# Rework of the half-precision split, the column-sum fold, and the PE warm-up placement around the graph layer

A Trainium2 kernel in raw Bass, reviewed for correctness before it was run.

## The reference

~~~python
import numpy as np
import jax
import jax.numpy as jnp
def _softmax(x, axis=-1):
    return jax.nn.softmax(x, axis=axis)
def _gelu(x):
    return jax.nn.gelu(x, approximate=True)
def _silu(x):
    return jax.nn.silu(x)
def _sigmoid(x):
    return jax.nn.sigmoid(x)
def _layernorm(x, axis=-1, eps=1e-05):
    m = jnp.mean(x, axis=axis, keepdims=True)
    v = jnp.var(x, axis=axis, keepdims=True)
    return (x - m) / jnp.sqrt(v + eps)
def _scatter_add(tgt, idx, src, axis=0):
    return tgt.at[idx].add(src)
def _segment_sum(src, seg, n):
    return jax.ops.segment_sum(src, seg, n)
kernel_name = 'mk_conv_preact_d4_conv_nchw256_r4_035449'
def setup_inputs(seed: int=0):
    np.random.seed(seed)
    _w = jnp.asarray
    def _rec_inputs():
        import jax
        import jax.numpy as jnp
        _gk = jax.random.key(seed)
        x = -0.0003929 + 0.9999 * jax.random.normal(jax.random.fold_in(_gk, 1), (16, 64, 16, 16), jnp.float32)
        return x
    x = _rec_inputs()
    def _L0_conv_setup():
        import jax, jax.numpy as jnp
        import numpy as np
        def conv1x1(x, w, b):
            return jnp.einsum('bchw,oc->bohw', x, w) + b[None, :, None, None]
        def dwconv(x, w):
            return jax.lax.conv_general_dilated(x, w, window_strides=(1, 1), padding='SAME', dimension_numbers=('NCHW', 'OIHW', 'NCHW'), feature_group_count=x.shape[1])
        key = jax.random.key(seed)
        ks = jax.random.split(key, 14)
        B, C, H, W = (16, 64, 16, 16)
        OC = C // 16
        WSCALE = 0.05
        r = lambda k, shape: jax.random.normal(k, shape, dtype=jnp.float32) * WSCALE
        return {'x': jax.random.normal(ks[0], (B, C, H, W), dtype=jnp.float32), 'conv_w': r(ks[1], (C + 4, C)), 'conv_b': r(ks[2], (C + 4,)), 'fw3': r(ks[3], (C, 1, 3, 3)), 'fw5': r(ks[4], (C, 1, 5, 5)), 'fw7': r(ks[5], (C, 1, 7, 7)), 'key_w': r(ks[6], (1, C)), 'key_b': r(ks[7], (1,)), 'v1_w': r(ks[8], (OC, C)), 'v1_b': r(ks[9], (OC,)), 'ln_w': jnp.ones((OC,), dtype=jnp.float32), 'ln_b': jnp.zeros((OC,), dtype=jnp.float32), 'v2_w': r(ks[10], (C, OC)), 'v2_b': r(ks[11], (C,))}
    _L0_conv_all = _L0_conv_setup()
    _L0_conv_in = {k: v for k, v in _L0_conv_all.items() if k in ('conv_w', 'conv_b', 'fw3', 'fw5', 'fw7', 'key_w', 'key_b', 'v1_w', 'v1_b', 'ln_w', 'ln_b', 'v2_w', 'v2_b')}
    del _L0_conv_all
    def _L1_conv_setup():
        import jax, jax.numpy as jnp
        import numpy as np
        C = 64
        G = 8
        K = 9
        DWK = 3
        OFFSET_SCALE = 1.0
        N, H, W = (8, 16, 16)
        key = jax.random.key(seed)
        ks = jax.random.split(key, 6)
        def init(k, shape, fan):
            return jax.random.normal(k, shape, jnp.float32) * fan ** (-0.5)
        return {'x': jax.random.normal(ks[0], (N, C, H, W), jnp.float32), 'dw_w': init(ks[1], (C, 1, DWK, DWK), DWK * DWK), 'dw_b': jnp.zeros((C,), jnp.float32), 'om_w': init(ks[2], (G * K * 3, C), C) * 0.01, 'om_b': jnp.zeros((G * K * 3,), jnp.float32), 'vp_w': init(ks[3], (C, C), C), 'vp_b': jnp.zeros((C,), jnp.float32), 'op_w': init(ks[4], (C, C), C)}
    _L1_conv_all = _L1_conv_setup()
    _L1_conv_in = {k: v for k, v in _L1_conv_all.items() if k in ('dw_w', 'dw_b', 'om_w', 'om_b', 'vp_w', 'vp_b', 'op_w')}
    del _L1_conv_all
    def _L2_conv_setup():
        import jax, jax.numpy as jnp
        import numpy as np
        B, C, H, W = (2, 64, 16, 16)
        EPS = 1e-08
        key = jax.random.key(seed)
        x = jax.random.normal(key, (B, C, H, W), dtype=jnp.float32)
        return {'x': x}
    _L2_conv_all = _L2_conv_setup()
    _L2_conv_in = {k: v for k, v in _L2_conv_all.items() if k in ()}
    del _L2_conv_all
    def _L3_conv_setup():
        import jax, jax.numpy as jnp
        import numpy as np
        from functools import partial
        B, C_IN, C_OUT, K, H, W = (32, 64, 64, 3, 56, 56)
        STRIDE, PAD = (1, 1)
        @jax.custom_vjp
        def sign_ste(x):
            return jnp.where(x > 0, 1.0, -1.0).astype(x.dtype)
        def _sign_fwd(x):
            return (sign_ste(x), x)
        def _sign_bwd(x, g):
            return (g * (jnp.abs(x) <= 1).astype(g.dtype),)
        sign_ste.defvjp(_sign_fwd, _sign_bwd)
        key = jax.random.key(seed)
        k_x, k_w = jax.random.split(key)
        x = jax.random.normal(k_x, (B, C_IN, H, W), dtype=jnp.float32)
        fan_in = C_IN * K * K
        bound = 1.0 / np.sqrt(fan_in)
        weight = jax.random.uniform(k_w, (C_OUT, C_IN, K, K), dtype=jnp.float32, minval=-bound, maxval=bound)
        alpha = jnp.zeros((C_IN, 1, 1), dtype=jnp.float32)
        return {'x': x, 'alpha': alpha, 'weight': weight}
    _L3_conv_all = _L3_conv_setup()
    _L3_conv_in = {k: v for k, v in _L3_conv_all.items() if k in ('alpha', 'weight')}
    del _L3_conv_all
    return {'x': x, 'L0_conv_conv_w': _L0_conv_in['conv_w'], 'L0_conv_conv_b': _L0_conv_in['conv_b'], 'L0_conv_fw3': _L0_conv_in['fw3'], 'L0_conv_fw5': _L0_conv_in['fw5'], 'L0_conv_fw7': _L0_conv_in['fw7'], 'L0_conv_key_w': _L0_conv_in['key_w'], 'L0_conv_key_b': _L0_conv_in['key_b'], 'L0_conv_v1_w': _L0_conv_in['v1_w'], 'L0_conv_v1_b': _L0_conv_in['v1_b'], 'L0_conv_ln_w': _L0_conv_in['ln_w'], 'L0_conv_ln_b': _L0_conv_in['ln_b'], 'L0_conv_v2_w': _L0_conv_in['v2_w'], 'L0_conv_v2_b': _L0_conv_in['v2_b'], 'L1_conv_dw_w': _L1_conv_in['dw_w'], 'L1_conv_dw_b': _L1_conv_in['dw_b'], 'L1_conv_om_w': _L1_conv_in['om_w'], 'L1_conv_om_b': _L1_conv_in['om_b'], 'L1_conv_vp_w': _L1_conv_in['vp_w'], 'L1_conv_vp_b': _L1_conv_in['vp_b'], 'L1_conv_op_w': _L1_conv_in['op_w'], 'L3_conv_alpha': _L3_conv_in['alpha'], 'L3_conv_weight': _L3_conv_in['weight']}
def reference(x, L0_conv_conv_w, L0_conv_conv_b, L0_conv_fw3, L0_conv_fw5, L0_conv_fw7, L0_conv_key_w, L0_conv_key_b, L0_conv_v1_w, L0_conv_v1_b, L0_conv_ln_w, L0_conv_ln_b, L0_conv_v2_w, L0_conv_v2_b, L1_conv_dw_w, L1_conv_dw_b, L1_conv_om_w, L1_conv_om_b, L1_conv_vp_w, L1_conv_vp_b, L1_conv_op_w, L3_conv_alpha, L3_conv_weight):
    import jax
    import jax.numpy as jnp
    def _L0_conv_ref(x, conv_w, conv_b, fw3, fw5, fw7, key_w, key_b, v1_w, v1_b, ln_w, ln_b, v2_w, v2_b):
        import jax, jax.numpy as jnp
        import numpy as np
        def conv1x1(x, w, b):
            return jnp.einsum('bchw,oc->bohw', x, w) + b[None, :, None, None]
        def dwconv(x, w):
            return jax.lax.conv_general_dilated(x, w, window_strides=(1, 1), padding='SAME', dimension_numbers=('NCHW', 'OIHW', 'NCHW'), feature_group_count=x.shape[1])
        B, C, H, W = x.shape
        t = conv1x1(x, conv_w, conv_b)
        ctx, gates = (t[:, :C], t[:, C:])
        ctx_all = jnp.zeros_like(ctx)
        for l, fw in enumerate((fw3, fw5, fw7)):
            ctx = jax.nn.gelu(dwconv(ctx, fw), approximate=False)
            ctx_all = ctx_all + ctx * gates[:, l:l + 1]
        ctx_global = jnp.mean(ctx, axis=(2, 3), keepdims=True)
        ctx_all = ctx_all + ctx_global * gates[:, 3:4]
        k = conv1x1(ctx_all, key_w, key_b).reshape(B, H * W)
        k = jax.nn.softmax(k, axis=1)
        q = ctx_all.reshape(B, C, H * W)
        qk = jnp.einsum('bcn,bn->bc', q, k)[:, :, None, None]
        v = conv1x1(qk, v1_w, v1_b)
        mu = jnp.mean(v, axis=(1, 2, 3), keepdims=True)
        var = jnp.var(v, axis=(1, 2, 3), keepdims=True)
        v = (v - mu) * jax.lax.rsqrt(var + 1e-05)
        v = v * ln_w[None, :, None, None] + ln_b[None, :, None, None]
        v = jax.nn.relu(v)
        v = conv1x1(v, v2_w, v2_b)
        return ctx_all + v
    def _L1_conv_ref(x, dw_w, dw_b, om_w, om_b, vp_w, vp_b, op_w):
        import jax, jax.numpy as jnp
        import numpy as np
        C = 64
        G = 8
        K = 9
        DWK = 3
        OFFSET_SCALE = 1.0
        N, H, W = (8, 16, 16)
        n, c, h, w = x.shape
        cg = c // G
        L = h * w
        xf = x.transpose(0, 2, 3, 1).reshape(n, L, c)
        value = (xf @ vp_w.T + vp_b).reshape(n, L, G, cg)
        om_in = jax.lax.conv_general_dilated(x, dw_w, (1, 1), 'SAME', feature_group_count=c, dimension_numbers=('NCHW', 'OIHW', 'NCHW')) + dw_b[None, :, None, None]
        om = om_in.transpose(0, 2, 3, 1).reshape(n, L, c) @ om_w.T + om_b
        om = om.reshape(n, h, w, G, K * 3)
        off = om[..., :2 * K].reshape(n, h, w, G, K, 2) * OFFSET_SCALE
        mask = om[..., 2 * K:]
        d = jnp.arange(-1, 2, dtype=jnp.float32)
        dy, dx = jnp.meshgrid(d, d, indexing='ij')
        base = jnp.stack([dy.ravel(), dx.ravel()], -1)
        py = jnp.arange(h, dtype=jnp.float32).reshape(1, h, 1, 1, 1) + base[:, 0].reshape(1, 1, 1, 1, K) + off[..., 0]
        px = jnp.arange(w, dtype=jnp.float32).reshape(1, 1, w, 1, 1) + base[:, 1].reshape(1, 1, 1, 1, K) + off[..., 1]
        y0 = jnp.floor(py)
        x0 = jnp.floor(px)
        ty = py - y0
        tx = px - x0
        y0i = y0.astype(jnp.int32)
        x0i = x0.astype(jnp.int32)
        def gather(yi, xi, wgt):
            valid = (yi >= 0) & (yi < h) & (xi >= 0) & (xi < w)
            idx = jnp.clip(yi, 0, h - 1) * w + jnp.clip(xi, 0, w - 1)
            idx = idx.transpose(0, 1, 2, 4, 3).reshape(n, L * K, G)[..., None]
            g = jnp.take_along_axis(value, idx, axis=1)
            g = g.reshape(n, h, w, K, G, cg).transpose(0, 1, 2, 4, 3, 5)
            return g * (wgt * valid)[..., None]
        sampled = gather(y0i, x0i, (1 - ty) * (1 - tx)) + gather(y0i, x0i + 1, (1 - ty) * tx) + gather(y0i + 1, x0i, ty * (1 - tx)) + gather(y0i + 1, x0i + 1, ty * tx)
        out = jnp.einsum('nhwgk,nhwgkc->nhwgc', mask, sampled)
        out = out.reshape(n, L, c) @ op_w.T
        return out.reshape(n, h, w, c).transpose(0, 3, 1, 2)
    def _L2_conv_ref(x):
        import jax, jax.numpy as jnp
        import numpy as np
        B, C, H, W = (2, 64, 16, 16)
        EPS = 1e-08
        Bs, Cs, Hs, Ws = x.shape
        N = Bs * Hs * Ws
        X = x.reshape(Cs, N).T
        b, h, w = jnp.meshgrid(jnp.arange(Bs), jnp.arange(Hs), jnp.arange(Ws), indexing='ij')
        cb, ch, cw = (b.ravel(), h.ravel(), w.ravel())
        dist = jnp.abs(cb[:, None] - cb[None, :]) + jnp.abs(ch[:, None] - ch[None, :]) + jnp.abs(cw[:, None] - cw[None, :])
        A = (dist == 1).astype(X.dtype) + jnp.eye(N, dtype=X.dtype)
        nrm = jnp.maximum(jnp.sqrt(jnp.sum(X * X, axis=1)), EPS)
        sim = X @ X.T / (nrm[:, None] * nrm[None, :])
        m = (A + sim) * 0.5
        d = jnp.exp(jnp.diagonal(m) - jax.nn.logsumexp(m, axis=1))
        out = jax.nn.relu(X * d[:, None])
        return out.reshape(Bs, Cs, Hs, Ws)
    def _L3_conv_ref(x, alpha, weight):
        import jax, jax.numpy as jnp
        import numpy as np
        from functools import partial
        B, C_IN, C_OUT, K, H, W = (32, 64, 64, 3, 56, 56)
        STRIDE, PAD = (1, 1)
        @jax.custom_vjp
        def sign_ste(x):
            return jnp.where(x > 0, 1.0, -1.0).astype(x.dtype)
        def _sign_fwd(x):
            return (sign_ste(x), x)
        def _sign_bwd(x, g):
            return (g * (jnp.abs(x) <= 1).astype(g.dtype),)
        sign_ste.defvjp(_sign_fwd, _sign_bwd)
        a_bin = sign_ste(x - alpha[None])
        w_bin = sign_ste(weight)
        out = jax.lax.conv_general_dilated(a_bin, w_bin, window_strides=(STRIDE, STRIDE), padding=((PAD, PAD), (PAD, PAD)), dimension_numbers=('NCHW', 'OIHW', 'NCHW'))
        return out
    def _gn(v, G=32, eps=1e-05):
        B_, C_, H_, W_ = v.shape
        g = v.reshape(B_, G, C_ // G, H_, W_)
        m = jnp.mean(g, axis=(2, 3, 4), keepdims=True)
        s = jnp.var(g, axis=(2, 3, 4), keepdims=True)
        return ((g - m) / jnp.sqrt(s + eps)).reshape(v.shape)
    def _ln_c(v, eps=1e-06):
        m = jnp.mean(v, axis=1, keepdims=True)
        s = jnp.var(v, axis=1, keepdims=True)
        return (v - m) / jnp.sqrt(s + eps)
    def _ln_t(v, eps=1e-05):
        m = jnp.mean(v, axis=-1, keepdims=True)
        s = jnp.var(v, axis=-1, keepdims=True)
        return (v - m) / jnp.sqrt(s + eps)
    def _to_tokens(v):
        B_, C_, H_, W_ = v.shape
        return v.reshape(B_, C_, H_ * W_).transpose(0, 2, 1)
    def _from_tokens(t, like):
        B_, C_, H_, W_ = like.shape
        return t.transpose(0, 2, 1).reshape(B_, C_, H_, W_)
    x = x + _L0_conv_ref(_gn(x), L0_conv_conv_w, L0_conv_conv_b, L0_conv_fw3, L0_conv_fw5, L0_conv_fw7, L0_conv_key_w, L0_conv_key_b, L0_conv_v1_w, L0_conv_v1_b, L0_conv_ln_w, L0_conv_ln_b, L0_conv_v2_w, L0_conv_v2_b)
    x = x + _L1_conv_ref(_gn(x), L1_conv_dw_w, L1_conv_dw_b, L1_conv_om_w, L1_conv_om_b, L1_conv_vp_w, L1_conv_vp_b, L1_conv_op_w)
    x = x + _L2_conv_ref(_gn(x))
    x = x + _L3_conv_ref(_gn(x), L3_conv_alpha, L3_conv_weight)
    return x
_drawn_inputs = setup_inputs
def setup_inputs(seed=0):
    import zlib
    import numpy as np
    out = dict(_drawn_inputs(seed))
    spreads = {'L0_conv_ln_w': (1.0, 0.2),
     'L0_conv_ln_b': (0.0, 0.1),
     'L1_conv_dw_b': (0.0, 0.1),
     'L1_conv_om_b': (0.0, 0.1),
     'L1_conv_vp_b': (0.0, 0.1),
     'L3_conv_alpha': (0.0, 0.1)}
    factors = {'L0_conv_fw7': 4.393, 'L0_conv_key_w': 53.319, 'L0_conv_v1_w': 2.883}
    for name, (base, spread) in spreads.items():
        noise = np.random.default_rng([zlib.crc32(name.encode()), seed]).standard_normal(out[name].shape)
        drawn = base * np.exp(spread * noise) if base else spread * noise
        out[name] = jnp.asarray(drawn.astype(out[name].dtype))
    for name, factor in factors.items():
        out[name] = (out[name] * factor).astype(out[name].dtype)
    return out
~~~

## The kernel before

This version passed the check below.

Parts that the change does not touch are left out, as marked.

~~~python
from contextlib import ExitStack
import concourse.bass as bass
from concourse import mybir
F32 = mybir.dt.float32
F16 = mybir.dt.float16
BF16 = mybir.dt.bfloat16
I32 = mybir.dt.int32
ALU = mybir.AluOpType
ACT = mybir.ActivationFunctionType
AX = mybir.AxisListType
B, C, HW, PX = 16, 64, 16, 256
P = 128
FULL = B * C * PX // P
NQ, N4 = 4, 4
G, C4, C2 = 8, 4, 2
TAPS = 9
MAPS = 27
NODE_BLOCKS = 32
REACH = 16
ARENA = 34816
SPLIT = 256.0
GN_EPS = 1e-5
SX_V1, SX_V2B, SX_DWB, SX_KEY, SX_N = 0, 32, 40, 48, 56
def bass_preact_convs(nc, x, toep3, toep5, toep7, toepd, pw0, pw1, pw2, bias_n, small_x, key_b,
                      row_n, v2_w, alpha, sign_w, out, upto=99):
    scratch_hat = nc.dram_tensor("scratch_hat", (B * C * PX,), F32, kind="Internal").ap()
    scratch_x2 = nc.dram_tensor("scratch_x2", (B * C * PX,), F32, kind="Internal").ap()
    scratch_x3 = nc.dram_tensor("scratch_x3", (B * C * PX,), F32, kind="Internal").ap()
    ctx = ExitStack()
    with ctx:
        def sb(name, cols, dt=F32):
            return ctx.enter_context(nc.sbuf_tensor(name, [P, cols], dt))[:, :]
# ... lines 33 to 38 left out
        def sem(name):
            if name not in sems:
                sems[name] = ctx.enter_context(nc.semaphore(name))
# ... lines 42 to 86 left out
        SLOT = PX + HW
# ... lines 88 to 111 left out
        RING, PRODUCTS = len(ring), 48
        A = sb("A", 3 * PX)
# ... lines 114 to 117 left out
        X64 = cut(0, 4096)
        XT, xx = cut(4096, 2048), cut(6144, 2048)
        sq = cut(8192, 2048)
        hm = cut(10240, 4096).bitcast(F16)
        wraw, wsgn = cut(12400, TAPS * P), cut(13600, 576).bitcast(BF16)
        HM = cut(14336, 2048).bitcast(F16)
        HH = cut(16384, 3072).bitcast(F16)
        MM = cut(19456, 3072).bitcast(F16)
        colacc = cut(22528, 48 * P)
        E = [cut(28672, 2048), cut(30720, 2048), cut(32768, 2048), cut(6144, 2048)]
        x2R = omN[0]
        xh2 = dN
        n2, rs = small[:, 0:32], small[:, 32:64]
        rowsum, row16, Ssum, dexp = small[:, 64:96], small[:, 96:128], small[:, 128:160], small[:, 160:192]
        rsS, simii = small[:, 192:224], small[:, 224:256]
        colsum = small[:, 300:332]
        o2, x3R = cut(0, 2048), cut(2048, 2048)
# ... lines 135 to 141 left out
        ps = ctx.enter_context(nc.psum_tensor("ps", [P, 4096], F32))[:, :]
# ... lines 143 to 147 left out
        CONV_BANKS = 7
# ... lines 149 to 155 left out
        W = TAPS * PX
# ... lines 157 to 160 left out
        def slow_vector(dve):
# ... lines 162 to 177 left out
            with dve.Fori(0, HW) as r:
                dve.tensor_scalar(hxS, PXc, xprime[:, 0:1], None, ALU.subtract)
                settle()
                dve.scalar_tensor_tensor(out=hxS, in0=hxS, scalar=-1.0, in1=hxS, op0=ALU.mult, op1=ALU.min)
# ... lines 182 to 186 left out
                with dve.Fori(0, HW) as s:
                    ys = ytile[:, bass.ds(s * HW, PX)]
                    for k in range(TAPS):
                        dve.tensor_tensor(out=hyS[:, k * PX:(k + 1) * PX], in0=PY[:, k * PX:(k + 1) * PX], in1=ys,
                                          op=ALU.subtract)
                    settle()
                    dve.scalar_tensor_tensor(out=hyS, in0=hyS, scalar=-1.0, in1=hyS, op0=ALU.mult, op1=ALU.min)
# ... lines 194 to 234 left out
        def _(sp):
# ... lines 236 to 260 left out
            if upto < 3:
                return
            sp.wait_ge(sem("x2_ready"), 4)
            for c4 in range(C4):
                sp.dma_start(nat(scratch_x2, c4), quad(xs, c4)).then_inc(sem("x2_out"), 16)
# ... lines 266 to 289 left out
        def _(pool):
# ... lines 291 to 361 left out
            pool.wait_ge(sem("window_done"), 1)
            pool.memset(colacc[:, 0:REACH * P], 0.0).then_inc(sem("col_near"), 1)
            pool.memset(colacc[:, REACH * P:48 * P], 0.0).then_inc(sem("col_far"), 1)
            pool.wait_ge(sem("turn_done"), 12)
            pool.memset(wraw, 0.0).then_inc(sem("wraw_zero"), 1)
# ... lines 367 to 370 left out
            for b2 in range(2):
                link(pool.memset(view(wsgn, 64 * (1 - b2), [(P, TAPS), (1, 64)], 64 * b2, 64), 0.0))
                pool.tensor_scalar(view(wsgn, 64 * b2, [(P, TAPS), (1, 64)], 64 * b2, 64),
                                   view(wraw, 64 * b2, [(P, TAPS), (1, 64)], 64 * b2, 64), 2.0, None,
                                   ALU.subtract).then_inc(sem("wsgn"), 1)
            pool.wait_ge(sem("wsgn"), 2)
            pool.memset(apad, 0.0).then_inc(sem("apad_zero"), 1)
        @block.scalar
        def _(act):
# ... lines 380 to 436 left out
            W = TAPS * PX
            def sizes(dst, src, n, turned):
                act.wait_ge(sem("maps_turned"), turned)
                act.activation(dst[:, W:W + n], omX[:, src:src + n], ACT.Abs).then_inc(sem("sizes"), 1)
            def go_beyond(col, dst, n):
                act.wait_ge(sem("sizes"), col + 1)
                act.activation(beyond[:, 0:n], dst[:, W:W + n], ACT.Relu, bias=minus_one[:, :],
                               accum_out=over[:, col:col + 1]).then_inc(sem("over"), 1)
            def hats_x(ky, n, sides):
                act.wait_ge(sem("over"), 3 if ky == 0 else 4)
                for dx in range(3):
                    def taps(t, c):
                        return view(t, c + (3 * ky + dx) * PX, [(3 * PX, n), (1, PX)])
                    ins = act.activation(taps(hx, W), taps(hx, W), ACT.Identity, scale=nvalid[:, dx + 1:dx + 2],
                                         bias=valid[:, dx + 1:dx + 2])
                    if sides:
                        act.activation(taps(hx, 0), taps(omX, 2 * W), ACT.Relu, scale=nvalid[:, dx:dx + 1])
                        ins = act.activation(taps(hx, 2 * W), taps(omX, 2 * W), ACT.Relu, scale=valid[:, dx + 2:dx + 3])
                ins.then_inc(sem("hats_x"), 1)
            evacuate(0, 0)
            evacuate(0, 1)
            evacuate(1, 0)
            sizes(hy, 0, 8 * PX, 4)
            evacuate(1, 1)
            go_beyond(0, hy, 8 * PX)
            evacuate(2, 0)
            sizes(hy[:, 8 * PX:], 8 * PX, PX, 8)
            go_beyond(1, hy[:, 8 * PX:], PX)
            evacuate(2, 1)
            evacuate(3, 0)
            sizes(hx, 2 * W, 6 * PX, 12)
            evacuate(3, 1)
            go_beyond(2, hx, 6 * PX)
            hats_x(0, 2, False)
            sizes(hx[:, 6 * PX:], 2 * W + 6 * PX, 3 * PX, 16)
            go_beyond(3, hx[:, 6 * PX:], 3 * PX)
            hats_x(2, 1, True)
            if upto < 3:
                return
            root(rstd[:, 0:4], view(mv, 1, [(2, 4)]))
            act.wait_ge(sem("xhat2"), 4)
            for c4 in range(C4):
                act.dma_start(nat(scratch_hat, c4), quad(xh2, c4)).then_inc(sem("hat_out"), 16)
            act.wait_ge(sem("hat_out"), 64)
            for h in range(2):
                act.dma_start(view(X64, h * 2048, [(1, 2048)], 0, 64),
                              dram(scratch_hat, h * 2048, [(4096, 64), (1, 2048)])).then_inc(sem(f"X64_in{h}"), 16)
            for q in range(4):
                act.wait_ge(sem("xt_done"), q + 1)
                act.activation(sq[:, q * 512:(q + 1) * 512], bank(q), ACT.Square).then_inc(sem("sq"), 1)
            for q in range(4):
                if q == 2:
                    root(rs, n2, add_eps=False)
                act.activation(XT[:, q * 512:(q + 1) * 512], bank(q), ACT.Copy).then_inc(sem("xt"), 1)
            for q in range(4):
                act.wait_ge(sem("xx"), q + 1)
                act.activation(view(hm, q * 2048 + 64, [(256, 8), (1, 64)]), view(xx, q * 512, [(64, 8), (1, 64)]),
                               ACT.Copy).then_inc(sem("h_copy"), 1)
                act.wait_ge(sem("m_half"), q + 1)
                act.activation(view(hm, q * 2048 + 192, [(256, 8), (1, 64)]), view(hm, q * 2048 + 128, [(256, 8), (1, 64)]),
                               ACT.Copy).then_inc(sem("m_copy"), 1)
            for q in range(4):
                act.wait_ge(sem("turn_done"), 3 * q + 2)
                act.activation(HM[:, q * 1024:(q + 1) * 1024], turned(q, 1), ACT.Copy).then_inc(sem("HM"), 1)
            def span_exp(i, k):
                act.wait_ge(sem("span_done"), i + 1)
                act.activation(E[k], ps[:, (k % 2) * 2048:(k % 2 + 1) * 2048], ACT.Exp, scale=0.5 / SPLIT ** 2,
                               accum_out=rowsum[:, bass.ds(i, 1)]).then_inc(sem("exp_done"), 1)
            for i in range(4):
                span_exp(i, i)
            with act.Fori(1, NODE_BLOCKS // 4) as it:
                for k in range(4):
                    act.wait_ge(sem("col_near"), 4 * it + k - 2)
                    span_exp(4 * it + k, k)
            for t in range(2):
                act.wait_ge(sem("col_near"), NODE_BLOCKS - 2 + t)
                act.wait_ge(sem("far_done"), t + 1)
                act.activation(E[t], ps[:, t * 2048:(t + 1) * 2048], ACT.Exp, scale=0.5 / SPLIT ** 2).then_inc(sem("exp_done"), 1)
            act.wait_ge(sem("simii"), 1)
            act.activation(dexp, simii, ACT.Exp, scale=0.5, bias=half[:, :]).then_inc(sem("dexp"), 1)
            act.wait_ge(sem("table"), 3)
            load_table(ACT.Sqrt)
            if upto < 4:
                return
            for h in (1, 0):
                act.wait_ge(sem(f"x3_out{h}"), 16)
                act.dma_start(view(x3N, h * 1024, [(PX, 4), (1, PX)]),
                              dram(scratch_x3, h * 131072, [(PX, P), (32768, 4), (1, PX)])).then_inc(sem(f"x3N_in{h}"), 16)
                root(rstd[:, 4 * h:4 * h + 4], pvar[:, 4 * h:4 * h + 4])
        @block.vector
        def _(dve):
            done = [0]
            def link(ins):
                ins.then_inc(sem("dve_step"), 1)
                done[0] += 1
                dve.wait_ge(sem("dve_step"), done[0])
            last, roots = [None], [0]
            def inverse_root(t, least=None, meanwhile=None):
                roots[0] += 1
                last[0].then_inc(sem("root_asked"), 1)
                if meanwhile is not None:
                    meanwhile()
                dve.wait_ge(sem("root_given"), roots[0])
                if least is not None:
                    link(dve.tensor_scalar(t, t, least, None, ALU.max))
                link(dve.reciprocal(t, t))
            def group_norm(dst, ready, before=None):
                for q in range(NQ):
                    if before is not None:
                        before(q)
                    ins = dve.bn_stats(stats[:, 6 * q:6 * q + 6], xs[:, q * 512:(q + 1) * 512])
                    if q == NQ - 1:
                        link(ins)
                for q in range(NQ):
                    ins = dve.bn_aggr(mv[:, 2 * q:2 * q + 2], stats[:, 6 * q:6 * q + 6])
                last[0] = ins
                inverse_root(rstd[:, 0:4])
                for q in range(NQ):
                    dve.tensor_scalar(dst[:, q * 512:(q + 1) * 512], xs[:, q * 512:(q + 1) * 512], mv[:, 2 * q:2 * q + 1],
                                      rstd[:, q:q + 1], ALU.subtract, ALU.mult).then_inc(sem(ready), 1)
            dve.memset(keyb, 0.0).then_inc(sem("keyb_zero"), 1)
            dve.memset(wt3, 0.0).then_inc(sem("wt3_zero"), 1)
# ... lines 559 to 628 left out
            dve.tensor_tensor(out=view(kC, 0, [(HW, HW), (1, HW)], 0, 64), in0=view(kS, 0, [(HW, HW), (1, HW)], 0, 64),
                              in1=view(bank(3), 0, [(0, HW), (1, HW)], 0, 64), op=ALU.subtract).then_inc(sem("key_centred"), 1)
            global_added(0)
            dve.wait_ge(sem("key_exp"), 1)
# ... lines 633 to 642 left out
            inverse_root(vrs[0:16, :], meanwhile=lambda: turned_back(0))
            link(dve.tensor_scalar(vrow[0:16, :], vrow[0:16, :], vmv[0:16, 0:1], vrs[0:16, 0:1], ALU.subtract, ALU.mult))
            link(dve.tensor_tensor(out=vrow[0:16, :], in0=vrow[0:16, :], in1=rowN[0:16, 4:8], op=ALU.mult))
            link(dve.tensor_tensor(out=vrow[0:16, :], in0=vrow[0:16, :], in1=rowN[0:16, 8:12], op=ALU.add))
# ... lines 647 to 679 left out
            W = TAPS * PX
# ... lines 681 to 757 left out
                        dve.wait_ge(sem("window_prod"), m - 6)
                        row_folds(by, fold)
                        weights = row_weights(fold[0])
                    for bx in (0, 4, 1, 2, 3):
                        for hh in range(2):
                            if m in (3, 5):
                                dve.wait_ge(sem("window_prod"), m - 1)
                            if m == 6:
                                dve.wait_ge(sem("hats_x"), 2)
                            if m >= RING and m < PRODUCTS + 2:
                                dve.wait_ge(sem("window_added"), m - RING + 1)
                            ins = dve.tensor_tensor(out=view(ring[m % RING], 0, [(PX, 4), (1, PX)]),
                                                    in0=view(vsh[bx], hh * 4 * 320 + by * HW, [(320, 4), (1, PX)]),
                                                    in1=view(weights[bx], 0, [(0, 4), (1, PX)]), op=ALU.mult)
                            if m < PRODUCTS:
                                ins.then_inc(sem("window_prod"), 1)
                            else:
                                link(ins)
                                part = ring[(m - 2) % RING]
                                dve.tensor_tensor(out=part, in0=part, in1=ring[m % RING],
                                                  op=ALU.add).then_inc(sem("window_prod"), 1)
                            m += 1
                dve.wait_ge(sem("window_added"), PRODUCTS)
                dve.memset(scr16, 0.0).then_inc(sem("window_sum"), 1)
            with dve.Else():
                dve.wait_ge(sem("maps_turned"), 16)
                dve.wait_ge(sem("hats_x"), 2)
                dve.wait_ge(sem("vsh_in"), 64)
                slow_vector(dve)
            dve.wait_ge(sem("window_sum"), 1)
            for nq in range(NQ):
                dve.transpose(to_rows_in(oN, nq), cols(ps, 0, PX, nq)).then_inc(sem("window_turned"), 1)
            dve.wait_ge(sem("window_turned"), 4)
            dve.memset(scr16, 0.0).then_inc(sem("window_done"), 1)
            def add_output(q):
                if q % 2 == 0:
                    for s in range(2):
                        dve.wait_ge(sem("op_done"), q + s + 1)
                        v = view(xs, q * 512 + s * PX, [(512, 2), (1, PX)])
                        ins = dve.tensor_tensor(out=v, in0=v, in1=view(bank(4 + q + s), 0, [(PX, 2), (1, PX)]), op=ALU.add)
                        ins.then_inc(sem("x2_ready"), 1)
                dve.wait_ge(sem("x2_ready"), 2 * (q // 2) + 2)
            if upto < 3:
                for q in range(NQ):
                    add_output(q)
                return
            group_norm(xh2, "xhat2", add_output)
            for q in range(4):
                dve.wait_ge(sem("sq"), q + 1)
                last[0] = dve.tensor_reduce(n2[:, 8 * q:8 * q + 8], view(sq, q * 512, [(64, 8), (1, 64)]), AX.X, ALU.add)
            inverse_root(rs, 1e-8)
            link(dve.tensor_scalar(rsS, rs, SPLIT, None, ALU.mult))
            link(dve.tensor_tensor(out=simii, in0=n2, in1=rs, op=ALU.mult))
            dve.tensor_tensor(out=simii, in0=simii, in1=rs, op=ALU.mult).then_inc(sem("simii"), 1)
            for q in range(4):
                dve.wait_ge(sem("xt"), q + 1)
                dve.tensor_tensor(out=view(xx, q * 512, [(64, 8), (1, 64)]), in0=view(XT, q * 512, [(64, 8), (1, 64)]),
                                  in1=view(rsS, q * 8, [(1, 8), (0, 64)]), op=ALU.mult).then_inc(sem("xx"), 1)
                dve.wait_ge(sem("xx"), q + 1)
                dve.tensor_copy(view(hm, q * 2048, [(256, 8), (1, 64)]),
                                view(xx, q * 512, [(64, 8), (1, 64)])).then_inc(sem("h_half"), 1)
                dve.wait_ge(sem("h_half"), q + 1)
                dve.tensor_tensor(out=view(hm, q * 2048 + 128, [(256, 8), (1, 64)]),
                                  in0=view(xx, q * 512, [(64, 8), (1, 64)]),
                                  in1=view(hm, q * 2048, [(256, 8), (1, 64)]), op=ALU.subtract).then_inc(sem("m_half"), 1)
            for q in range(4):
                for t, (dst, which) in enumerate(((HH, 0), (MM, 2))):
                    dve.wait_ge(sem("turn_done"), 3 * q + which + 1)
                    dve.tensor_copy(dst[:, q * 1024:(q + 1) * 1024], turned(q, which)).then_inc(sem("HHMM"), 1)
            def add_span(i, k):
                dve.wait_ge(sem("exp_done"), i + 1)
                for name, lo, hi in (("col_far", 8, REACH), ("col_near", 1, 8)):
                    dve.wait_ge(sem(name), i + 1)
                    cc = colacc[:, bass.ds((i + lo) * P, (hi - lo) * P)]
                    dve.tensor_tensor(out=cc, in0=cc, in1=E[k][:, lo * P:hi * P], op=ALU.add).then_inc(sem(name), 1)
            with dve.Fori(0, NODE_BLOCKS // 4) as it:
                for k in range(4):
                    add_span(4 * it + k, k)
            dve.wait_ge(sem("dexp"), 1)
            dve.wait_ge(sem("x2R_in"), 16)
            for h in (1, 0):
                n, c = slice(16 * h, 16 * h + 16), h * 1024
                if h == 0:
                    dve.wait_ge(sem("col_far"), NODE_BLOCKS + 1)
                    dve.wait_ge(sem("col_near"), NODE_BLOCKS + 1)
                    dve.tensor_tensor(out=colacc[:, 0:2048], in0=colacc[:, 0:2048], in1=colacc[:, 4096:6144],
                                      op=ALU.add).then_inc(sem("col_folded"), 1)
                dve.wait_ge(sem("exp_done"), NODE_BLOCKS + 2 - h)
                link(dve.tensor_reduce(row16[:, n], view(E[1 - h], 0, [(P, 16), (1, P)]), AX.X, ALU.add))
                dve.wait_ge(sem("col_turned"), 2 - h)
                dve.tensor_tensor(out=Ssum[:, n], in0=rowsum[:, n], in1=row16[:, n], op=ALU.add)
                link(dve.tensor_reduce(colsum[:, n], view(ps, (1 - h) * 2048, [(P, 16), (1, P)]), AX.X, ALU.add))
                link(dve.tensor_tensor(out=Ssum[:, n], in0=Ssum[:, n], in1=colsum[:, n], op=ALU.add))
                link(dve.reciprocal(Ssum[:, n], Ssum[:, n]))
                link(dve.tensor_tensor(out=Ssum[:, n], in0=Ssum[:, n], in1=dexp[:, n], op=ALU.mult))
                link(dve.tensor_tensor(out=view(o2, c, [(64, 16), (1, 64)]), in0=view(XT, c, [(64, 16), (1, 64)]),
                                       in1=view(Ssum, 16 * h, [(1, 16), (0, 64)]), op=ALU.mult))
                dve.scalar_tensor_tensor(out=x3R[:, c:c + 1024], in0=o2[:, c:c + 1024], scalar=0.0, in1=x2R[:, c:c + 1024],
                                         op0=ALU.max, op1=ALU.add).then_inc(sem("x3_ready"), 1)
            if upto < 4:
                return
            dve.wait_ge(sem("apad_zero"), 1)
            for h in (1, 0):
                dve.wait_ge(sem(f"x3N_in{h}"), 16)
                pst, pav, pvr, rsd = (t[:, 8 * h:8 * h + 8] if t is pstat or t is pavg else t[:, 4 * h:4 * h + 4]
                                      for t in (pstat, pavg, pvar, rstd))
                for b in range(4 * h, 4 * h + 4):
                    ins = dve.bn_stats(stats[:, 6 * b:6 * b + 6], x3N[:, b * PX:(b + 1) * PX])
                link(ins)
                for b in range(4 * h, 4 * h + 4):
                    ins = dve.bn_aggr(mv[:, 2 * b:2 * b + 2], stats[:, 6 * b:6 * b + 6])
                link(ins)
                means, variances = view(mv, 8 * h, [(2, 4)]), view(mv, 8 * h + 1, [(2, 4)])
                dve.tensor_copy(pst[:, 0:4], means)
                link(dve.tensor_tensor(out=pst[:, 4:8], in0=means, in1=means, op=ALU.mult))
                dve.tensor_tensor(out=pst[:, 4:8], in0=pst[:, 4:8], in1=variances, op=ALU.add).then_inc(sem("pstat"), 1)
                dve.wait_ge(sem("pair_done"), 2 - h)
                link(dve.tensor_copy(pav, bank(h, 8)))
                link(dve.tensor_tensor(out=pvr, in0=pav[:, 0:4], in1=pav[:, 0:4], op=ALU.mult))
                last[0] = dve.tensor_tensor(out=pvr, in0=pav[:, 4:8], in1=pvr, op=ALU.subtract)
                inverse_root(rsd)
                for b in range(4):
                    v = slice((4 * h + b) * PX, (4 * h + b + 1) * PX)
                    ins = dve.tensor_scalar(sgn[:, v], x3N[:, v], pav[:, b:b + 1], rsd[:, b:b + 1], ALU.subtract, ALU.mult)
                link(ins)
                dve.tensor_scalar(view(apad, h * 4 * 324 + 19, [(324, 4), (18, 16), (1, 16)]),
                                  view(sgn, h * 1024, [(PX, 4), (16, 16), (1, 16)]), alphaT[:, 0:1], 0.5,
                                  ALU.is_gt, ALU.subtract).then_inc(sem("apad"), 1)
            for i, q in enumerate((2, 3, 0, 1)):
                dve.wait_ge(sem("l3_done"), i + 1)
                dve.tensor_tensor(out=yout[:, q * 512:(q + 1) * 512], in0=x3N[:, q * 512:(q + 1) * 512],
                                  in1=bank(2 + q), op=ALU.add).then_inc(sem("y_ready"), 1)
        @block.tensor
        def _(pe):
            def pointwise(dst, w, nset, s, src, h, ready):
                for c2 in range(C2):
                    ins = pe.matmul(dst, w[:, (c2 * nset + s) * P:(c2 * nset + s + 1) * P],
                                    view(src, h * 1024 + c2 * PX, [(512, 2), (1, PX)]), start=(c2 == 0), stop=(c2 == 1))
                ins.then_inc(sem(ready), 1)
            def depthwise(dst, wt, k, src, g, ready):
                r = k // 2
                rows = [0] + [d for d in range(-r, r + 1) if d]
                for n, dy in enumerate(rows):
                    y0, y1 = max(0, -dy), HW - max(0, dy)
                    ins = pe.matmul(view(dst, y0 * HW, [(1, (y1 - y0) * HW)]), view(wt, g * k + dy + r, [(8 * k, P)]),
                                    view(src, g * PX + (y0 + dy) * HW, [(1, (y1 - y0) * HW)]),
                                    start=(n == 0), stop=(n == k - 1))
                ins.then_inc(sem(ready), 1)
            def key_values(g):
# ... lines 907 to 909 left out
                return pe.matmul(bank(7, SLOT), kvk[:, g * P:(g + 1) * P], ctx_all[:, g * SLOT:(g + 1) * SLOT],
                                 start=(g == 0), stop=(g == G - 1))
            def warm_up(n, b=7):
                for _ in range(n):
                    ins = pe.matmul(bank(b, P), ident, ident, start=True, stop=True)
                ins.then_inc(sem("warm"), 1)
            pe.wait_ge(sem("ident_ready"), 1)
            pe.wait_ge(sem("x_in"), 64)
            warm_up(12)
            pe.wait_ge(sem("k0_ready"), 1)
            for h in range(2):
# ... lines 921 to 949 left out
            pe.wait_ge(sem("v1_rows"), 2)
            pe.matmul(view(bank(2), 128, [(1, 4)], 0, 16), Fy[64:P, :], view(mean256, 64, [(HW, 4)], 64, 64), start=True, stop=True)
            pe.matmul(view(bank(2), 256, [(1, 1)], 0, 16), Ey[64:P, :], view(mean256, 64, [(1, 1)], 64, 64), start=True,
                      stop=True).then_inc(sem("v1_done"), 1)
            pe.wait_ge(sem("v1_relu"), 1)
            pe.transpose(view(bank(2), 320, [(1, HW)], 0, 32), vwide[0:16, :], ident[0:16, 0:16]).then_inc(sem("v1_turned"), 1)
            pe.wait_ge(sem("vdiag"), 1)
            pe.wait_ge(sem("v2k_ready"), 1)
            pe.matmul(bank(3)[:, 128:256], v2k[0:32, :], vdiag[0:32, :], start=True, stop=True).then_inc(sem("v2_done"), 1)
            if upto < 2:
                return
            pe.wait_ge(sem("x1_ready"), 8)
            warm_up(14)
            pe.wait_ge(sem("xX_turned"), 4)
            pe.wait_ge(sem("wtd_in"), 128)
            for g in range(G):
                depthwise(view(bank(g // 2), (g % 2) * PX, [(1, PX)]), wtd, 3, xX, g, "dw_done")
            pe.wait_ge(sem("k1_ready"), 1)
            for h in range(2):
                for s in range(2):
                    pointwise(bank(4 + 2 * s + h), k1, 10, 8 + s, xh1, h, "value_done")
            pe.wait_ge(sem("dN_ready"), 4)
            pe.wait_ge(sem("dw_bias"), G)
            def size_of_offsets():
                pe.wait_ge(sem("over_rows"), 1)
                pe.matmul(bank(4)[0:1, 0:1], oversum, ones[:, 0:1], start=True, stop=True).then_inc(sem("over_all"), 1)
            for js in range(4):
                for h in range(2):
                    for s in range(2):
                        if js == 1:
                            pe.wait_ge(sem("value_bias"), 2 * h + s + 1)
                        elif js > 1:
                            pe.wait_ge(sem("maps_bias"), 4 * (js - 2) + 2 * h + s + 1)
                        pointwise(bank(4 * (js % 2) + 2 * s + h), k1, 10, 2 * js + s, dN, h, "maps_done")
            pe.wait_ge(sem("maps_bias"), 13)
            size_of_offsets()
            pe.wait_ge(sem("flag"), 1)
            far = pe.value_load(flag[0:1, 0:1], min_val=0, max_val=1)
            with pe.If(far == 0):
                for m in range(PRODUCTS):
                    pe.wait_ge(sem("window_prod"), m + 1 if m < PRODUCTS - 2 else m + 3)
                    for q in range(2):
                        ins = pe.matmul(bank(2 * (m % 2) + q), ident, view(ring[m % RING], 512 * q, [(1, 512)]),
                                        start=(m < 2), stop=(m >= PRODUCTS - 2))
                    ins.then_inc(sem("window_added"), 1)
            with pe.Else():
                slow_tensor(pe)
            pe.wait_ge(sem("k2_ready"), 1)
            for h in range(2):
                pe.wait_ge(sem("window_turned"), 2 * h + 2)
                for s in range(2):
                    pointwise(bank(4 + 2 * h + s), k2, 2, s, oN, h, "op_done")
            if upto < 3:
                return
            for q in range(4):
                pe.wait_ge(sem(f"X64_in{q // 2}"), 16)
                for j in range(8):
                    i = 8 * q + j
                    ins = pe.transpose(view(bank(q), 64 * j, [(1, 64)]), X64[0:64, i * P:(i + 1) * P], ident[0:64, 0:64])
                ins.then_inc(sem("xt_done"), 1)
            pe.wait_ge(sem("graph_ready"), 1)
            pe.wait_ge(sem("xt"), 4)
            pe.wait_ge(sem("x2_ready"), 4)
            for q in range(4):
                pe.wait_ge(sem("h_half"), q + 1)
                pe.wait_ge(sem("m_copy"), q + 1)
                pe.wait_ge(sem("h_copy"), q + 1)
                for which in range(3):
                    t = 3 * q + which
                    if t >= 8:
                        for name, n in free_turned[t - 8]:
                            pe.wait_ge(sem(name), n)
                    for j in range(8):
                        ins = pe.transpose(view(turned(q, which), P * j, [(1, P)]),
                                           view(hm, (8 * q + j) * 256 + 64 * which, [(1, P)]), ident16)
                    ins.then_inc(sem("turn_done"), 1)
            pe.wait_ge(sem("HM"), 4)
            pe.wait_ge(sem("HHMM"), 8)
            def half_products(dst, i, col, n, stop=True):
                w = HM[:, bass.ts(i, P)] if not isinstance(i, int) else HM[:, i * P:(i + 1) * P]
                pe.matmul(dst, w, HH[:, col:col + n], start=True, stop=False)
                return pe.matmul(dst, w, MM[:, col:col + n], start=False, stop=stop)
            def span(i, k, edges):
                if not isinstance(i, int) or i >= 2:
                    pe.wait_ge(sem("exp_done"), i - 1)
                b0 = (k % 2) * 4
                w = HM[:, bass.ds(i * P, P)]
                for q in range(4):
                    for t, m in enumerate((HH, MM)):
                        ins = pe.matmul(bank(b0 + q), w, m[:, bass.ds(i * P + 512 * q, 512)], start=(t == 0),
                                        stop=(t == 1 and q > 0))
                    if q == 0:
                        ins = pe.matmul(bank(b0, edges.ap[1][1]), identS, edges, start=False, stop=True)
                ins.then_inc(sem("span_done"), 1)
            even, odd = adj16[:, 0:3 * P], adj16[:, 3 * P:6 * P]
            for k in range(4):
                span(k, k, (even, odd)[k % 2])
            pe.wait_ge(sem("wrap_in"), 32)
            with pe.Fori(1, NODE_BLOCKS // 4 - 1) as it:
                for k in range(4):
                    span(4 * it + k, k, (even, odd)[k % 2])
            for k, edges in enumerate((even, odd, adj_last, adj16[:, 3 * P:4 * P])):
                span(NODE_BLOCKS - 4 + k, k, edges)
            for t in range(2):
                pe.wait_ge(sem("exp_done"), NODE_BLOCKS - 1 + t)
                for i in range(REACH):
                    ins = half_products(view(ps, t * 2048 + i * P, [(1, P)]), i + REACH * (1 - t), (i + REACH * t) * P, P)
                ins.then_inc(sem("far_done"), 1)
            pe.wait_ge(sem("col_far"), NODE_BLOCKS + 1)
            pe.wait_ge(sem("col_near"), NODE_BLOCKS + 1)
            for h in (1, 0):
                pe.wait_ge(sem("exp_done"), NODE_BLOCKS + 2 - h)
                if h == 0:
                    pe.wait_ge(sem("col_folded"), 1)
                for i in range(16):
                    ins = pe.transpose(view(ps, (1 - h) * 2048 + i * P, [(1, P)]), colacc[:, (16 * h + i) * P:(16 * h + i + 1) * P],
                                       ident)
                ins.then_inc(sem("col_turned"), 1)
            if upto < 4:
                return
            def pair_means(h):
                pe.wait_ge(sem("pstat"), 2 - h)
                pe.matmul(bank(h, 8), pair_mean, pstat[:, 8 * h:8 * h + 8], start=True, stop=True).then_inc(sem("pair_done"), 1)
            pe.wait_ge(sem("x3N_in1"), 16)
            warm_up(8, 0)
            pair_means(1)
            warm_up(12, 0)
            pe.wait_ge(sem("wsgn"), 2)
            pe.wait_ge(sem("warm"), 4)
            for i, q in enumerate((2, 3, 0, 1)):
                pe.wait_ge(sem("apad"), i // 2 + 1)
                for t in range(TAPS):
                    ky, kx = divmod(t, 3)
                    ins = pe.matmul(bank(2 + q), wsgn[:, t * P:(t + 1) * P],
                                    view(apad, 2 * q * 324 + ky * 18 + kx, [(324, 2), (18, 16), (1, 16)]),
                                    start=(t == 0), stop=(t == TAPS - 1))
                ins.then_inc(sem("l3_done"), 1)
                if i == 0:
                    pair_means(0)
def kernel(**inputs):
    import numpy as np
    import concourse.bacc as bacc
    from concourse.bass_utils import run_bass_kernel_spmd as run
    a = {k: np.asarray(v) for k, v in inputs.items()}
    arrays = lay_out(np, a)
    nc = bacc.Bacc("TRN2", target_bir_lowering=False, num_devices=1)
    args = [nc.dram_tensor(f"in_{n}", v.shape, mybir.dt.from_np(v.dtype), kind="ExternalInput").ap()
            for n, v in arrays.items()]
    args.append(nc.dram_tensor("out_0", (B * C * PX,), F32, kind="ExternalOutput").ap())
    bass_preact_convs(nc, *args)
    r = run(nc, [{f"in_{n}": v for n, v in arrays.items()}], core_ids=[0])
    return r.results[0]["out_0"].reshape(B, C, HW, HW)
def lay_out(np, a):
    f = np.float32
    def toeplitz(ws):
        k = ws.shape[-1]
        r = k // 2
        t = np.zeros((8, HW, HW, 8, k), f)
        w = ws.reshape(8, 8, k, k).transpose(1, 0, 2, 3)
        for x in range(HW):
            for x1 in range(max(0, x - r), min(HW, x + r + 1)):
                t[:, x1, x] = w[..., x1 - x + r]
        return t
    def rows(w):
        return w.reshape(-1, 8, 4, 2).transpose(2, 1, 3, 0).reshape(32, 2, -1)
    def outs(v):
        return v.reshape(v.shape[:-1] + (8, 4, 2)).transpose(tuple(range(v.ndim - 1)) + (v.ndim + 1, v.ndim, v.ndim - 1)) \
                .reshape(v.shape[:-1] + (2, 32))
    def gates(v):
        g = np.zeros(v.shape[:-1] + (4, 8), f)
        g[..., 0:4] = v[..., None, :]
        return g.reshape(v.shape[:-1] + (1, 32))
    def groups(v, n):
        m = -(-n // 8) * 8
        t = np.zeros(v.shape[:-2] + (8, m), f)
        t[..., :n] = v
        t = t.reshape(v.shape[:-2] + (4, 2, m // 8, 8))
        d = v.ndim - 2
        return t.transpose(tuple(range(d)) + (d + 2, d + 1, d, d + 3)).reshape(v.shape[:-2] + (m // 8 * 2, 32))
    def maps(v):
        v = v.reshape(v.shape[:-1] + (8, 27))
        return np.concatenate([v[..., 0:18:2], v[..., 18:27], v[..., 1:18:2]], axis=-1)
    w0, b0 = rows(a["L0_conv_conv_w"]), a["L0_conv_conv_b"]
# ... lines 1133 to 1151 left out
~~~

## The change

The change shortens the serial chain that splits the scaled node vectors into fp16 high and low halves. ScalarE now writes both copies of the high half in one broadcast activation, and VectorE scales the next quarter while it waits for that half. The fold of the wrapped column sums moves ahead of the row reductions, so the tensor engine can start the last transposes sooner, and the wait for the diagonal exponential moves down to just before its use. On the tensor engine, a warm-up burst is placed while the normalised activations travel through DRAM, and the two bursts before the last convolution are dropped.

~~~diff
--- before.py
+++ after.py
@@ -487,15 +487,17 @@
             for q in range(4):
                 if q == 2:
                     root(rs, n2, add_eps=False)
                 act.activation(XT[:, q * 512:(q + 1) * 512], bank(q), ACT.Copy).then_inc(sem("xt"), 1)
-            for q in range(4):
-                act.wait_ge(sem("xx"), q + 1)
-                act.activation(view(hm, q * 2048 + 64, [(256, 8), (1, 64)]), view(xx, q * 512, [(64, 8), (1, 64)]),
-                               ACT.Copy).then_inc(sem("h_copy"), 1)
-                act.wait_ge(sem("m_half"), q + 1)
-                act.activation(view(hm, q * 2048 + 192, [(256, 8), (1, 64)]), view(hm, q * 2048 + 128, [(256, 8), (1, 64)]),
-                               ACT.Copy).then_inc(sem("m_copy"), 1)
+            for q in range(5):
+                if q < 4:
+                    act.wait_ge(sem("xx"), q + 1)
+                    act.activation(view(hm, q * 2048, [(256, 8), (64, 2), (1, 64)]), view(xx, q * 512, [(64, 8), (0, 2), (1, 64)]),
+                                   ACT.Copy).then_inc(sem("h_half"), 1)
+                if q:
+                    act.wait_ge(sem("m_half"), q)
+                    act.activation(view(hm, q * 2048 - 1856, [(256, 8), (1, 64)]),
+                                   view(hm, q * 2048 - 1920, [(256, 8), (1, 64)]), ACT.Copy).then_inc(sem("m_copy"), 1)
             for q in range(4):
                 act.wait_ge(sem("turn_done"), 3 * q + 2)
                 act.activation(HM[:, q * 1024:(q + 1) * 1024], turned(q, 1), ACT.Copy).then_inc(sem("HM"), 1)
             def span_exp(i, k):
@@ -808,19 +810,18 @@
             inverse_root(rs, 1e-8)
             link(dve.tensor_scalar(rsS, rs, SPLIT, None, ALU.mult))
             link(dve.tensor_tensor(out=simii, in0=n2, in1=rs, op=ALU.mult))
             dve.tensor_tensor(out=simii, in0=simii, in1=rs, op=ALU.mult).then_inc(sem("simii"), 1)
-            for q in range(4):
-                dve.wait_ge(sem("xt"), q + 1)
-                dve.tensor_tensor(out=view(xx, q * 512, [(64, 8), (1, 64)]), in0=view(XT, q * 512, [(64, 8), (1, 64)]),
-                                  in1=view(rsS, q * 8, [(1, 8), (0, 64)]), op=ALU.mult).then_inc(sem("xx"), 1)
-                dve.wait_ge(sem("xx"), q + 1)
-                dve.tensor_copy(view(hm, q * 2048, [(256, 8), (1, 64)]),
-                                view(xx, q * 512, [(64, 8), (1, 64)])).then_inc(sem("h_half"), 1)
-                dve.wait_ge(sem("h_half"), q + 1)
-                dve.tensor_tensor(out=view(hm, q * 2048 + 128, [(256, 8), (1, 64)]),
-                                  in0=view(xx, q * 512, [(64, 8), (1, 64)]),
-                                  in1=view(hm, q * 2048, [(256, 8), (1, 64)]), op=ALU.subtract).then_inc(sem("m_half"), 1)
+            for q in range(5):
+                if q < 4:
+                    dve.wait_ge(sem("xt"), q + 1)
+                    dve.tensor_tensor(out=view(xx, q * 512, [(64, 8), (1, 64)]), in0=view(XT, q * 512, [(64, 8), (1, 64)]),
+                                      in1=view(rsS, q * 8, [(1, 8), (0, 64)]), op=ALU.mult).then_inc(sem("xx"), 1)
+                if q:
+                    dve.wait_ge(sem("h_half"), q)
+                    dve.tensor_tensor(out=view(hm, q * 2048 - 1920, [(256, 8), (1, 64)]),
+                                      in0=view(xx, q * 512 - 512, [(64, 8), (1, 64)]),
+                                      in1=view(hm, q * 2048 - 2048, [(256, 8), (1, 64)]), op=ALU.subtract).then_inc(sem("m_half"), 1)
             for q in range(4):
                 for t, (dst, which) in enumerate(((HH, 0), (MM, 2))):
                     dve.wait_ge(sem("turn_done"), 3 * q + which + 1)
                     dve.tensor_copy(dst[:, q * 1024:(q + 1) * 1024], turned(q, which)).then_inc(sem("HHMM"), 1)
@@ -832,22 +833,21 @@
                     dve.tensor_tensor(out=cc, in0=cc, in1=E[k][:, lo * P:hi * P], op=ALU.add).then_inc(sem(name), 1)
             with dve.Fori(0, NODE_BLOCKS // 4) as it:
                 for k in range(4):
                     add_span(4 * it + k, k)
-            dve.wait_ge(sem("dexp"), 1)
+            dve.wait_ge(sem("col_far"), NODE_BLOCKS + 1)
+            dve.wait_ge(sem("col_near"), NODE_BLOCKS + 1)
+            dve.tensor_tensor(out=colacc[:, 0:2048], in0=colacc[:, 0:2048], in1=colacc[:, 4096:6144],
+                              op=ALU.add).then_inc(sem("col_folded"), 1)
             dve.wait_ge(sem("x2R_in"), 16)
             for h in (1, 0):
                 n, c = slice(16 * h, 16 * h + 16), h * 1024
-                if h == 0:
-                    dve.wait_ge(sem("col_far"), NODE_BLOCKS + 1)
-                    dve.wait_ge(sem("col_near"), NODE_BLOCKS + 1)
-                    dve.tensor_tensor(out=colacc[:, 0:2048], in0=colacc[:, 0:2048], in1=colacc[:, 4096:6144],
-                                      op=ALU.add).then_inc(sem("col_folded"), 1)
                 dve.wait_ge(sem("exp_done"), NODE_BLOCKS + 2 - h)
                 link(dve.tensor_reduce(row16[:, n], view(E[1 - h], 0, [(P, 16), (1, P)]), AX.X, ALU.add))
                 dve.wait_ge(sem("col_turned"), 2 - h)
                 dve.tensor_tensor(out=Ssum[:, n], in0=rowsum[:, n], in1=row16[:, n], op=ALU.add)
                 link(dve.tensor_reduce(colsum[:, n], view(ps, (1 - h) * 2048, [(P, 16), (1, P)]), AX.X, ALU.add))
+                dve.wait_ge(sem("dexp"), 1)
                 link(dve.tensor_tensor(out=Ssum[:, n], in0=Ssum[:, n], in1=colsum[:, n], op=ALU.add))
                 link(dve.reciprocal(Ssum[:, n], Ssum[:, n]))
                 link(dve.tensor_tensor(out=Ssum[:, n], in0=Ssum[:, n], in1=dexp[:, n], op=ALU.mult))
                 link(dve.tensor_tensor(out=view(o2, c, [(64, 16), (1, 64)]), in0=view(XT, c, [(64, 16), (1, 64)]),
@@ -1000,21 +1000,23 @@
                 for s in range(2):
                     pointwise(bank(4 + 2 * h + s), k2, 2, s, oN, h, "op_done")
             if upto < 3:
                 return
+            pe.wait_ge(sem("x2_ready"), 4)
+            pe.wait_ge(sem("hat_out"), 16)
+            warm_up(8)
             for q in range(4):
                 pe.wait_ge(sem(f"X64_in{q // 2}"), 16)
                 for j in range(8):
                     i = 8 * q + j
                     ins = pe.transpose(view(bank(q), 64 * j, [(1, 64)]), X64[0:64, i * P:(i + 1) * P], ident[0:64, 0:64])
                 ins.then_inc(sem("xt_done"), 1)
             pe.wait_ge(sem("graph_ready"), 1)
             pe.wait_ge(sem("xt"), 4)
-            pe.wait_ge(sem("x2_ready"), 4)
             for q in range(4):
                 pe.wait_ge(sem("h_half"), q + 1)
+                pe.wait_ge(sem("m_half"), q + 1)
                 pe.wait_ge(sem("m_copy"), q + 1)
-                pe.wait_ge(sem("h_copy"), q + 1)
                 for which in range(3):
                     t = 3 * q + which
                     if t >= 8:
                         for name, n in free_turned[t - 8]:
@@ -1069,14 +1071,11 @@
                 return
             def pair_means(h):
                 pe.wait_ge(sem("pstat"), 2 - h)
                 pe.matmul(bank(h, 8), pair_mean, pstat[:, 8 * h:8 * h + 8], start=True, stop=True).then_inc(sem("pair_done"), 1)
-            pe.wait_ge(sem("x3N_in1"), 16)
-            warm_up(8, 0)
             pair_means(1)
-            warm_up(12, 0)
             pe.wait_ge(sem("wsgn"), 2)
-            pe.wait_ge(sem("warm"), 4)
+            pe.wait_ge(sem("warm"), 3)
             for i, q in enumerate((2, 3, 0, 1)):
                 pe.wait_ge(sem("apad"), i // 2 + 1)
                 for t in range(TAPS):
                     ky, kx = divmod(t, 3)
~~~

## The check

The check is the build for the chip, then a run in the instruction-level simulator with its race detector on. The run must end, and the outputs must be finite and agree with the reference within bounds. The ways it can end:

A. it passes
B. a data race: two accesses to the same memory (SBUF, PSUM or DRAM) that nothing orders, a PSUM bank conflict among them
C. a semaphore race: a wait that different increments can meet, or an increment or clear that is not ordered with a wait and can change what the wait sees
D. deadlock or hang: instructions wait on each other for ever, whether the build finds the cycle, the simulator stops, or the run times out
E. NaN or inf turns up in an output or on the way
F. wrong values: finite, but they differ from the reference by more than the check allows
G. a read of memory that was never written or still holds another tile's data, or an access out of bounds
H. the build refuses the kernel: no space, an operand or instruction that the hardware rules do not allow, or a check of the builder such as low-precision accumulation
I. the chip stops the program with an error

## The review, before the run

**hm, xx (SBUF).** ScalarE now writes `[(256, 8), (64, 2), (1, 64)]` at `q * 2048`, which covers columns 0–127 of each 256-column group. The low half lands at 128 (`q * 2048 - 1920`) and its copy at 192 (`q * 2048 - 1856`), each for quarter q-1. The layout stays h, h, m, m, so the slices at 0, 64 and 128 still turn into hh, hm and mm. The largest index is 8191 of 8192 fp16 columns. The input has three free dimensions with a zero step in the middle, and its shape matches the output's.

VectorE no longer waits on its own `xx`. It reads `xx` of quarter q-1 after `dve.wait_ge(sem("h_half"), q)`. ScalarE raised that only after `act.wait_ge(sem("xx"), q)`, so the order holds through ScalarE. PE waits on `h_half`, `m_half` and `m_copy` at q+1, which covers every writer and reader of `hm` before `turn_done` lets Pool clear `wraw`. The reuse of `xx` as `E[3]` is ordered by the same waits.

**Counts in the skewed loops.** `xx`, `h_half`, `m_half` and `m_copy` each reach 4. At trip q, ScalarE needs `xx` q+1, then `m_half` q. VectorE makes `xx` q+1 before it waits for `h_half` q. No cycle. No visible line still waits on `h_copy`.

**Column fold.** `col_far` and `col_near` each reach 1 + 32 = 33, which equals `NODE_BLOCKS + 1`. The fold writes `colacc[:, 0:2048]`. PE's h = 1 transposes read 2048:4096 and the h = 0 transposes wait on `col_folded`. Safe. The later `dexp` wait still precedes the multiply that reads `dexp`.

**Warm-up and PSUM.** The new `warm_up(8)` writes bank 7. VectorE last reads that bank in `add_output(2)`, and `x2_ready` 4 covers the read. Banks 4–7 stay guarded for the fp16 transposes, because that wait only moved earlier in PE order. `warm` is now raised three times (12, 14, 8), which matches `wait_ge(sem("warm"), 3)`. Without the later bursts, `pair_means(1)` writes bank 1 after `pstat`, which VectorE raises after its linked read of banks 0–3.

**hat_out, the least trusted place.** ScalarE issues four DMAs in a row, each `.then_inc(sem("hat_out"), 16)`, with no wait between them. The old code had one visible wait on this semaphore, for the full 64. The new line is `pe.wait_ge(sem("hat_out"), 16)`.

The count of 16 does not belong to the first DMA. Parts of several may add up to 16. The Trainium skill's page "DMA: Bandwidth & Descriptors" says that DMAs from one issuing engine do not complete in FIFO order, and that a shared semaphore can reach an intermediate count before the earlier DMA has landed.

No data hangs on this wait. `warm_up` reads only `ident`, and the `X64` transposes have their own `X64_in0` and `X64_in1`. The values should therefore be right. A detector that checks whether a wait has a determinate set of increments would still object.

The rest of the visible code avoids this form. DMA semaphores are awaited at their full total (`x_in` 64, `wtd_in` 128, `vsh_in` 64, `wrap_in` 32), and halves that need separate waits have their own names (`X64_in{h}`, `x3_out{h}`, `x3N_in{h}`). This is the only partial wait on a shared DMA semaphore in view. The doubt left is whether the detector treats four DMAs on one queue as ordered.

**Numerics.** The high half is rounded once, and both copies come from the same instruction. The low half is computed from the stored high half, so any rounding difference between engines cancels to first order.

**Chances.** A 27, B 4, C 62, D 2, E 0.5, F 1.5, G 1, H 2, I 0.

Forecast: C.

## The result

The version failed with a semaphore race.

~~~text
SemaphoreRace: PE (I-2017) waits for semaphore $171 hat_out >= 16, which can be met by Activation (I-425) (incremented it to 16) and also by Activation (I-428) (incremented it to 64): on hardware the wait may pass after either.
~~~

## The repair

A later version passed the same check. Against the failing version:

~~~diff
--- before.py
+++ after.py
@@ -995,29 +995,28 @@
             with pe.Else():
                 slow_tensor(pe)
             pe.wait_ge(sem("k2_ready"), 1)
             for h in range(2):
                 pe.wait_ge(sem("window_turned"), 2 * h + 2)
                 for s in range(2):
                     pointwise(bank(4 + 2 * h + s), k2, 2, s, oN, h, "op_done")
             if upto < 3:
                 return
-            pe.wait_ge(sem("x2_ready"), 4)
-            pe.wait_ge(sem("hat_out"), 16)
-            warm_up(8)
             for q in range(4):
                 pe.wait_ge(sem(f"X64_in{q // 2}"), 16)
                 for j in range(8):
                     i = 8 * q + j
                     ins = pe.transpose(view(bank(q), 64 * j, [(1, 64)]), X64[0:64, i * P:(i + 1) * P], ident[0:64, 0:64])
                 ins.then_inc(sem("xt_done"), 1)
             pe.wait_ge(sem("graph_ready"), 1)
+            pe.wait_ge(sem("x2_ready"), 4)
             pe.wait_ge(sem("xt"), 4)
+            warm_up(10)
             for q in range(4):
                 pe.wait_ge(sem("h_half"), q + 1)
                 pe.wait_ge(sem("m_half"), q + 1)
                 pe.wait_ge(sem("m_copy"), q + 1)
                 for which in range(3):
                     t = 3 * q + which
                     if t >= 8:
                         for name, n in free_turned[t - 8]:
                             pe.wait_ge(sem(name), n)
~~~

## Which parts matter

Each of these was run through the same check:

- only the part of the repair at lines 1004 to 1006 (from `pe.wait_ge(sem("x2_ready"), 4)`) of the failing version: deadlocked ("DeadlockException: Deadlock detected! / simulate(): machine quiescent with 18 timeline(s) still parked — deadlock: /   core 0 I-127: parked on SemWait { wait: SyncWait { sync_type: semaphore, id: 125, ant_name: Some("y_ready"), wait_mode: sem_ge_imm, wait_value: Some(1), wait_reg: None }, receive_overhead_ns: 0 }")
- only the part of the repair at lines 1014 to 1015 (from `pe.wait_ge(sem("xt"), 4)`) of the failing version: failed with a semaphore race, as before

## Why

**The fault.** One line causes the message: PE's new `pe.wait_ge(sem("hat_out"), 16)`, placed before `warm_up(8)`.

ScalarE raises that semaphore in a loop of four trips: `act.dma_start(nat(scratch_hat, c4), quad(xh2, c4)).then_inc(sem("hat_out"), 16)`. Nothing stands between the trips, so all four DMAs can be in flight together. Counted in program order, the trips take the semaphore to 16, 32, 48 and 64. The message names the first and last of these values: I-425 "incremented it to 16" and I-428 "incremented it to 64".

A threshold of 16 on a total of 64 does not say which DMA has finished. The Trainium skill's page "DMA: Bandwidth & Descriptors" says that DMAs from one issuing engine need not complete in issue order, and that increments of several DMAs in flight on one semaphore can mix. The wait can therefore pass after different increments.

ScalarE's own `act.wait_ge(sem("hat_out"), 64)` has no such doubt, because 64 needs all four DMAs. It was in the version that passed, and the repair leaves it alone.

**What removes it.** The first part of the repair deletes three PE lines, the `hat_out` wait among them. Run alone, it no longer gave the semaphore race but deadlocked. The second part, run alone, adds `x2_ready` and `warm_up(10)` further down, keeps the bad wait, and failed as before. So the deletion removes the race.

**Why the deletion alone hangs.** The explanation comes from counting. The three lines also held `warm_up(8)`, one of the three visible bursts that raise `warm` once each. Without it the visible total is two, from `warm_up(12)` and `warm_up(14)`.

Later in PE's order, after `pair_means(1)`, stands `pe.wait_ge(sem("warm"), 3)`, and no later burst exists to meet it. PE stops there, before the last convolution and before `pair_means(0)`, which is issued inside that convolution's loop.

In its h = 0 trip VectorE then waits for `pair_done` to reach 2. It never gets to the final adds that raise `y_ready`. The printed message shows a timeline parked on `y_ready` >= 1, which fits the end of this chain. `warm_up(10)` restores the third increment.

**Cure or silence.** The ambiguous wait is gone, so this is a cure. No operand depended on it: `warm_up` reads only `ident`, and the `X64` transposes wait on `X64_in0` and `X64_in1`. The burst gave up its place under the DRAM round trip and now follows `xt` 4.

**What has nothing to do with it.** The fp16 split, the fold of the column sums and the moved `dexp` wait are untouched by the repair, and the repaired version passed.

**Not settled.** The runs do not show whether the `x2_ready` wait, moved back after `graph_ready`, is needed for the pass. Two other forms were not run: waiting for 64 in place of 16, and giving the first DMA a semaphore of its own. The exact rule by which the tool picked I-425 and I-428 is not printed either.

## On a chip

On a chip the wait could pass at a varying moment, since the skill page on DMA says that increments of several DMAs on one semaphore mix. By the code no data would be harmed: the burst reads only `ident`, it writes bank 7 after `x2_ready` 4, and the transposes have their own DMA semaphores, so only the timing of the warm-up would vary. None of this was run on a chip.

## The review in hindsight

The review forecast C and named the line that the tool named. The deciding step was to set the new threshold against the total: four DMAs with `.then_inc(sem("hat_out"), 16)` and no wait between them, against a wait for 16. From that came "The count of 16 does not belong to the first DMA."

It also kept the data question apart from the semaphore question. "No data hangs on this wait" did not lead it to call the wait safe. The comparison with the other DMA semaphores in view, which as far as the printed code shows are awaited at their full total or split by name, suggested that the new line broke the kernel's own habit.

Its count of `warm`, three bursts for a wait of 3, agrees with the partial run: taking one burst away without replacing it hung the kernel. The doubt it left, whether the detector orders four DMAs from one queue, is answered by the message. No real flaw appears in the places that the runs touch.

## What to carry to other kernels

When a change adds a wait on a semaphore that several DMAs raise, compare the threshold with the count already landed plus all increments that may be in flight together. A threshold that falls short of that sum but above the count already landed does not identify a DMA, even when all come from one engine, and the check refused it here although the wait only timed a warm-up. Forms to consider are a wait for the full total, or a semaphore of its own for the DMA of interest; neither was run in this place. When a line is deleted, count also what it raised: here the deleted burst fed a later wait, and the deletion alone deadlocked.
